# Two sparse feed-forward blocks around a chunked gated attention block

A Trainium2 kernel in raw Bass, and a series of changes to it. Each change is traced through the code, then its result is given.

The kernel runs three phases over 128-row tiles: a feed-forward block, an attention block with four-chunk recurrent state, and a second feed-forward block. Each engine has its own instruction stream, built from a list of stages with offsets, so that at step s a stage with offset k handles tile s + k. Data moves through SBUF buffers with two slots (`t.slot`) or four (`t.ring`), and through fixed PSUM banks. Ordering comes from explicit semaphores: `after` waits until a stage's counter covers a given tile, and `after_ring_dma` waits until a ring slot's DMA has added its 16. A lag in such a wait protects a slot that is about to be refilled.

## The inputs

The reference program's inputs, by name, type and shape:

~~~text
L0_attn_x: float32 [32, 512, 256]
L0_attn_Wq: float32 [256, 256]
L0_attn_Wk: float32 [256, 256]
L0_attn_Wv: float32 [256, 256]
L0_attn_Wf: float32 [256, 256]
L0_attn_g_norm_w: float32 [64]
L0_attn_Wo: float32 [256, 256]
L0_ffn_m1: float32 [256, 64]
L0_ffn_m2: float32 [64, 16, 64]
L0_ffn_mb: float32 [16, 64]
L0_ffn_w1: float32 [256, 16, 64]
L0_ffn_w2: float32 [64, 16, 256]
L0_ffn_b2: float32 [256]
~~~

## The kernel

This version passes the check below. Parts that the changes do not touch are left out, as marked.

~~~python
from contextlib import ExitStack
import concourse.bass as bass
from concourse import mybir
P = 128
BLOCK = 32
class Tile:
    def __init__(self, n0, base, tiles, i=None, unroll=2):
        self.n = n0 if i is None else i * unroll + n0
        self.row = self.n - base
        self.slot = n0 % 2
        self.half = n0 // 2 if i is None else i * (unroll // 2) + n0 // 2
        self.ring = n0 % 4
        self.chunk = (n0 - base) % 4
        self.quarter = n0 // 4 if i is None else i * (unroll // 4) + n0 // 4
        self.seq = (n0 - base) // 4 if i is None else i * (unroll // 4) + (n0 - base) // 4
        self.last = base + tiles
    def has(self, lag):
        return not isinstance(self.n, int) or 0 <= self.n - lag < self.last
def after(eng, sem, tile, lag=0):
    if tile.has(lag):
        eng.wait_ge(sem, tile.n + (1 - lag))
def after_dma(eng, sems, tile, lag=0):
    if tile.has(lag):
        eng.wait_ge(sems[tile.slot], tile.half * 16 + 16 * (1 - lag // 2))
def after_ring_dma(eng, sems, tile, lag=0):
    if tile.has(lag):
        back, ring = divmod(tile.ring - lag, 4)
        eng.wait_ge(sems[ring], tile.quarter * 16 + 16 * (1 + back))
def after_moves(eng, sems, tile, lag=0):
    if tile.has(lag):
        eng.wait_ge(sems[tile.slot], (tile.half * 16 + 16 * (1 - lag // 2)) * (P // BLOCK))
# ... lines 32 to 62 left out
def build(nc, a, out, tiles, d_model, d_ff, d2, d_low, heads):
    f32, f16, bf16 = mybir.dt.float32, mybir.dt.float16, mybir.dt.bfloat16
    ALU = mybir.AluOpType
    ACT = mybir.ActivationFunctionType
    AX = mybir.AxisListType
    KD = d_model // P
    KF = d_ff // P
    GROUPS = d_ff // d2
    BANK = 512
    EPS = 1e-5
    S_LOW = 64.0
    S_UP = 64.0
    S_DOWN = 16.0
    FFN_SCALE = 0.5 / (S_UP * S_DOWN)
    FLOOR = -3.0e38
    FAR_BELOW = -(2.0 ** 40)
    S_ATT = 64.0
    HD = d_model // heads
    PAIRS = d_model // P
    CHUNKS = 4
    GATE = 1.0 / 8.0
    QK_SCALE = float(HD) ** -0.5
    MIDDLE = P // 2
    ctx = ExitStack()
    with ctx:
        def sb(name, shape, dt=f32):
            return ctx.enter_context(nc.sbuf_tensor(name, shape, dt))
        def sem(name):
            return ctx.enter_context(nc.semaphore(name))
        def pair(name):
            return [sem(f"{name}0"), sem(f"{name}1")]
        def four(name):
            return [sem(f"{name}{r}") for r in range(4)]
        banks = ctx.enter_context(nc.psum_tensor("banks", [P, 8 * BANK], f32))
        def bank(first, count=1):
            return banks[:, first * BANK:(first + count) * BANK]
# ... lines 99 to 140 left out
        MASKS = 5 + P // HD
# ... lines 142 to 160 left out
            def load(self, sp, t, src_t):
                after(sp, self.centred, t, lag=2)
                sp.dma_start(self.x[:, t.slot], src_t[t.row]).then_inc(self.loaded[t.slot], 16)
# ... lines 164 to 171 left out
            def aggregate(self, dve, t):
                if isinstance(t.n, int):
                    after(dve, self.stats_made, t)
                nc.vector.bn_aggr(self.moments[:, t.slot], self.stats_sb[:, t.slot]).then_inc(self.moments_made, 1)
# ... lines 176 to 191 left out
            def turn_blocks(self, dve, t):
                after(dve, self.normed, t)
                after(dve, self.low_made, t, lag=2)
                nc.vector.transpose(self.blocks[:, t.slot], self.xn[:, t.slot]).then_inc(self.blocks_turned, 1)
# ... lines 196 to 201 left out
            def high(self, act, t, read):
                after_moves(act, self.moved, t)
                after(act, read, t, lag=4)
                nc.scalar.activation(self.xT_hl[:, t.ring, 0], self.xT[:, t.slot], ACT.Copy
                                     ).then_inc(self.high_made, 1)
            def low(self, pool, t):
                after(pool, self.high_made, t)
                nc.gpsimd.tensor_tensor(self.xT_hl[:, t.ring, 1], self.xT[:, t.slot],
                                        self.xT_hl[:, t.ring, 0], ALU.subtract).then_inc(self.low_made, 1)
        norm = Norm("ffn", x_in)
        norm2 = Norm("att", x_out)
        with ExitStack() as staging:
            def st(name, shape, dt=f32):
                return staging.enter_context(nc.sbuf_tensor(name, shape, dt))
# ... lines 216 to 228 left out
            def moved_rows(w):
                return w.rearrange("(q k d) n -> k d q n", k=KD, d=BLOCK)
            def twice(m1):
                return m1.rearrange("p k (h l) -> p k h l", h=2)
            def load_low_rank_in(sp):
                for k in range(KD):
                    sp.dma_start(m1_f[:, k, 0, :], moved_rows(a["m1"])[k]).then_inc(loaded["m1"], 16)
# ... lines 236 to 252 left out
            def load_projection(n, w):
                def load(sp):
                    for k in range(KD):
                        sp.dma_start(wqkfv_f[:, k, n], moved_rows(a[w])[k]).then_inc(loaded["wqkfv"], 16)
                return load
            def load_out_weights(sp):
                for k in range(KD):
                    sp.dma_start(wo_f[:, k], moved_rows(a["Wo"])[k]).then_inc(loaded["wo"], 16)
                    sp.dma_start(g_f[:, k], a["g"].rearrange("(k d q a) -> k d q a", k=KD, q=1, a=1)[k].broadcast_to(
                        [BLOCK, P // BLOCK, 1])).then_inc(loaded["g"], 16)
# ... lines 263 to 280 left out
            def make_attention_consts(pool):
# ... lines 282 to 295 left out
                pool.wait_ge(masks_made, 4)
                nc.gpsimd.tensor_scalar(ramp16[:, :], tri_f[:, :], GATE, None, ALU.mult).then_inc(masks_made, 1)
                nc.gpsimd.memset(own_head[:, :], 0.0).then_inc(masks_zeroed, 1)
                pool.wait_ge(masks_zeroed, 4)
                for h in range(P // HD):
# ... lines 301 to 310 left out
            def round_up(act):
                act.wait_ge(loaded["w1"], 16 * KD)
                nc.scalar.activation(w1_hl[:, 0], w1_f[:, :, :], ACT.Copy, scale=S_UP).then_inc(highs_made, 1)
            def round_down(act):
                act.wait_ge(loaded["w2"], 32)
                nc.scalar.activation(w2_hl[:, 0], w2_f[:, :, :], ACT.Copy, scale=S_DOWN).then_inc(highs_made, 1)
                act.wait_ge(loaded["b2"], 16)
                nc.scalar.activation(half_b2[:, :], b2_f[:, :], ACT.Copy, scale=0.5).then_inc(highs_made, 1)
# ... lines 319 to 324 left out
            def set_ffn_consts(dve):
                nc.vector.memset(step[:, :, :], 0.0).then_inc(consts_set, 1)
                nc.vector.memset(m2_low_mb[d_low:P, :], 0.0).then_inc(consts_set, 1)
                nc.vector.memset(low_h1[d_low:P, :, :], S_LOW).then_inc(consts_set, 1)
            def rest_of_low_rank_in(dve):
                dve.wait_ge(highs_made, 1)
                for k in range(KD):
                    last = nc.vector.scalar_tensor_tensor(twice(m1_hl[:, 1])[:, k],
                                                          m1_f[:, k].broadcast_to([P, 2, d_low]), S_LOW,
                                                          twice(m1_hl[:, 0])[:, k], ALU.mult, ALU.subtract)
                last.then_inc(lows_made, 1)
            def first_parts_of_bias(dve):
                dve.wait_ge(loaded["mb"], 16)
                nc.vector.tensor_scalar(mb_parts[:, 0], mb_f[:, :], S_LOW, None, ALU.mult).then_inc(mb_chain, 1)
                dve.wait_ge(mb_chain, 1)
                nc.vector.scalar_tensor_tensor(mb_rest[:, 0], mb_f[:, :], S_LOW, mb_parts[:, 0],
                                               ALU.mult, ALU.subtract).then_inc(mb_chain, 1)
            def rest_of_low_rank_out(dve):
                dve.wait_ge(mb_chain, 2)
# ... lines 344 to 352 left out
            def rest_of_up(dve):
                dve.wait_ge(highs_made, 3)
                nc.vector.scalar_tensor_tensor(w1_hl[:, 1], w1_f[:, :, :], S_UP, w1_hl[:, 0],
                                               ALU.mult, ALU.subtract).then_inc(lows_made, 1)
            def rest_of_down(dve):
                dve.wait_ge(highs_made, 4)
                nc.vector.scalar_tensor_tensor(w2_hl[:, 1], w2_f[:, :, :], S_DOWN, w2_hl[:, 0],
                                               ALU.mult, ALU.subtract).then_inc(lows_made, 1)
            def scale_out_weights(dve):
                dve.wait_ge(loaded["wo"], 16 * KD)
                dve.wait_ge(loaded["g"], 16 * KD)
                nc.vector.tensor_tensor(wo_f[:, :, :], wo_f[:, :, :], g_f[:, :, :].broadcast_to([P, KD, d_model]),
                                        ALU.mult).then_inc(wo_scaled, 1)
            def rest_of_attention(dve):
                dve.wait_ge(highs_made, 6)
                nc.vector.scalar_tensor_tensor(wqkfv_hl[:, 1],
                                               wqkfv_f[:, :, :, :].rearrange("p k n d -> p k (n d)"), S_ATT,
                                               wqkfv_hl[:, 0], ALU.mult, ALU.subtract).then_inc(lows_made, 1)
                dve.wait_ge(highs_made, 7)
                nc.vector.scalar_tensor_tensor(wo_hl[:, 1], wo_f[:, :, :], S_ATT, wo_hl[:, 0],
                                               ALU.mult, ALU.subtract).then_inc(lows_made, 1)
        def three(dst, left, right, blocks):
            last = None
# ... lines 376 to 380 left out
        def first_only(prepare, eng):
            def stage(t):
                if isinstance(t.n, int) and t.n == 0:
                    prepare(eng)
            return stage
        def ffn_phase(src, dst, base, starts_at, low_ps, res_ps, projected=None):
            src_t = src.rearrange("(t p) d -> t p d", p=P)
            dst_t = dst.rearrange("(t p) d -> t p d", p=P)
            UNROLL, LONGEST_LAG = (4 if projected is not None else 8), 4
            D = d_model
            PER_BANK = BANK // P
# ... lines 392 to 394 left out
            def is_first(t):
                return isinstance(t.n, int) and t.row == 0
            def on_sync(sp):
                def load_residual(t):
                    after(sp, out_made, t, lag=2)
                    sp.dma_start(x_res[:, t.slot], src_t[t.row]).then_inc(res_loaded[t.slot], 16)
                def store(t):
                    after(sp, out_made, t)
                    sp.dma_start(dst_t[t.row], x_out[:, t.slot]).then_inc(out_stored[t.slot], 16)
                def store_projected(t):
                    after(sp, vf_scaled, t)
                    after(sp, swish_made, t)
                    sp.dma_start(projected[t.row], qkvf_out[:, t.slot, 0:3]).then_inc(qkvf_stored[t.slot], 16)
                def store_gates(t):
                    after(sp, S["gate_low"], t)
                    sp.dma_start(gates_by_tile[t.row], gates_out[:, t.ring]).then_inc(gates_stored[t.ring], 16)
                def begin():
                    if not in_first:
                        for s in range(2):
                            sp.wait_ge(att_stored[s], 16 * 16)
                def finish_stores():
                    if in_first:
                        for r in range(4):
                            sp.wait_ge(gates_stored[r], 16 * tiles // 4)
                    for s in range(2):
                        if in_first:
                            sp.wait_ge(qkvf_stored[s], 16 * tiles // 2)
                        sp.wait_ge(out_stored[s], 16 * (base + tiles) // 2)
# ... lines 423 to 436 left out
            def on_gpsimd(pool):
                def add_bias(t):
                    if is_first(t):
                        pool.wait_ge(highs_made, 5)
                    after_dma(pool, res_loaded, t)
                    nc.gpsimd.tensor_tensor(x_res[:, t.slot], x_res[:, t.slot], half_b2[:, :],
                                            ALU.add).then_inc(res_biased, 1)
                stages = [(add_bias, -1), (lambda t: norm.low(pool, t), 3), (lambda t: norm.centre(pool, t), 5)]
                def gate_low(t):
                    after(pool, S["gate_high"], t)
                    high_low = halves_of(gates_out[:, t.ring])
                    nc.gpsimd.tensor_tensor(high_low[:, 1], logsig[:, t.slot], high_low[:, 0], ALU.subtract
                                            ).then_inc(S["gate_low"], 1)
                if in_first:
                    stages += [(lambda t: norm2.low(pool, t), -4), (lambda t: norm2.centre(pool, t), -2), (gate_low, -7),
                               (first_only(make_attention_consts, pool), 0)]
                    return Phase(stages, tiles, base, UNROLL, LONGEST_LAG, starts_at,
                                 lambda: make_ffn_consts(pool))
                return Phase(stages, tiles, base, UNROLL, LONGEST_LAG, starts_at)
            def on_scalar(act):
                def mid_high(t):
                    after(act, mid_picked, t)
                    after(act, res_done, t, lag=2)
                    nc.scalar.activation(midT_hl[:, t.slot, 0], mid_ps[t.slot], ACT.Relu
                                         ).then_inc(mid_high_made, 1)
# ... lines 462 to 505 left out
            def on_vector(dve):
                groups = runmax[:, :].rearrange("p (g d) -> p g d", g=GROUPS)
                def first_max(t):
# ... lines 509 to 512 left out
                    nc.vector.tensor_tensor_scan(runmax[:, :], restart[:, :], logits_ps[:, :], FLOOR,
                                                 ALU.add, ALU.max).then_inc(runmax_made, 1)
                def reached(t):
                    after(dve, runmax_made, t)
                    nc.vector.tensor_tensor(step[:, :, 1:d2 + 1], groups,
                                            groups[:, :, d2 - 1:d2].broadcast_to([P, GROUPS, d2]),
                                            ALU.is_equal).then_inc(step_made, 1)
# ... lines 520 to 526 left out
                def mid_low(t):
                    after(dve, mid_high_made, t)
                    nc.vector.scalar_tensor_tensor(midT_hl[:, t.slot, 1], mid_ps[t.slot], 0.0,
                                                   midT_hl[:, t.slot, 0], ALU.max,
                                                   ALU.subtract).then_inc(mid_low_made, 1)
                def low_low(t):
                    after(dve, low_high_made, t)
                    nc.vector.tensor_tensor(low_hl[d_low:P, t.slot], low_ps[d_low:P, :],
                                            low_hl[d_low:P, t.slot], ALU.subtract).then_inc(low_low_made, 1)
                def finish(t):
# ... lines 537 to 541 left out
                    nc.vector.scalar_tensor_tensor(x_out[:, t.slot],
                                                   res_ps, FFN_SCALE,
                                                   x_res[:, t.slot], ALU.mult, ALU.add).then_inc(out_made, 1)
                def blocks_of_x1(t):
                    after(dve, norm.stats_made, t, lag=-8)
                    after(dve, norm2.stats_made, t, lag=-1)
                    norm2.turn_blocks(dve, t)
# ... lines 549 to 568 left out
            def on_tensor(pe):
                def mask_logits(t):
# ... lines 571 to 581 left out
                    for c in range(2):
# ... lines 583 to 585 left out
                        last = nc.tensor.matmul(logits_ps[:, cols], low_h1[:, t.slot], m2_low_mb[:, cols],
                                                start=False, stop=True)
                    last.then_inc(logits_done, 1)
                def up(t):
                    if is_first(t) and in_first:
# ... lines 591 to 607 left out
                def pick(t):
# ... lines 609 to 611 left out
                    for c in range(KF):
                        cols = slice(c * P, (c + 1) * P)
                        last = nc.tensor.matmul(mid_ps[t.slot][:, cols], unpicked[:, t.slot, cols],
                                                far_ident[:, :], start=False, stop=True,
                                                skip_group_check=True)
                    last.then_inc(mid_picked, 1)
                def low_rank(t):
                    if is_first(t) and in_first:
# ... lines 620 to 631 left out
                def down(t):
# ... lines 633 to 635 left out
                    elif is_first(t):
                        pe.wait_ge(S["o_raw_made"], tiles)
                        pe.wait_ge(S["att_res_added"], tiles)
                    after(pe, mid_low_made, t)
# ... lines 640 to 670 left out
        def attention_phase(src, projected, dst, starts_at):
# ... lines 672 to 674 left out
            D = d_model
# ... lines 676 to 701 left out
            state = fb("state", [P, 2, 2, PAIRS, P])
            state_sum = fb("state_sum", [P, 2, PAIRS, P])
            o_raw = fb("o_raw", [P, 2, D])
            o_sq = fb("o_sq", [P, 2, D])
            o_sum = fb("o_sum", [P, 2, heads])
            o_sum_eps = fb("o_sum_eps", [P, 2, heads])
            o_rms = fb("o_rms", [P, 2, heads])
            o_norm = fb("o_norm", [P, 2, D])
            o_blocks = fb("o_blocks", [P, 2, D])
            oT_32 = fb("oT_32", [P, 2, KD, P])
            oT = fb("oT", [P, 2, 2, KD, P], f16)
            o_moved = pair("o_moved")
            gates_loaded, mixed_loaded, qkv_loaded = four("gates_loaded"), four("mixed_loaded"), four("qkv_loaded")
            mixed_rows = gates_d[MIDDLE:tiles * P - MIDDLE].rearrange("(t p) n d -> t p n d", p=P)
            res_loaded, x_res, x_out = pair("att_res_loaded"), att_x_res, att_x_out
            def heads_of(ap):
                return ap.rearrange("p (h m) -> p h m", h=heads)
            def pairs_of(ap):
                return ap.rearrange("p (a c) -> p a c", a=PAIRS)
            def per_head(ap):
                return ap.rearrange("p (h a) -> p h a", a=1).broadcast_to([P, heads, HD])
            LATER = range(1, CHUNKS)
            EARLIER = range(0, CHUNKS - 1)
            def after_chunk(eng, sem, t, counted, lag=0):
                chunk = (t.chunk - lag) % CHUNKS
                if chunk in counted and t.has(lag):
                    seq = t.seq + (t.chunk - lag) // CHUNKS
                    eng.wait_ge(sem, seq * len(counted) + chunk - counted[0] + 1)
            def after_last_chunk(eng, sem, t, counted, lag):
                if (t.chunk - lag) % CHUNKS not in counted:
                    lag += 1
                after_chunk(eng, sem, t, counted, lag)
            def on_sync(sp):
                def load_gates(t):
                    after(sp, S["St_made"], t, lag=4)
                    sp.dma_start(gates[:, t.ring], gates_by_tile[t.row]).then_inc(gates_loaded[t.ring], 16)
                def load_mixed(t):
                    if t.chunk:
                        after_chunk(sp, S["decay_col_done"], t, LATER, lag=4)
                        sp.dma_start(mixed[:, t.ring], mixed_rows[t.row - 1, :, 0:1]
                                     ).then_inc(mixed_loaded[t.ring], 16)
                def load_qkv(t):
                    after(sp, S["o_done"], t, lag=4)
                    sp.dma_start(qkv[:, t.ring], projected[t.row]).then_inc(qkv_loaded[t.ring], 16)
                def load_residual(t):
                    after(sp, S["att_res_added"], t, lag=2)
                    sp.dma_start(x_res[:, t.slot], src_t[t.row]).then_inc(res_loaded[t.slot], 16)
                def store(t):
                    after(sp, S["att_res_added"], t)
                    sp.dma_start(dst_t[t.row], x_out[:, t.slot]).then_inc(att_stored[t.slot], 16)
                def move_o(t):
                    after(sp, S["o_turned"], t)
                    for b in range(P // BLOCK):
                        rows = slice(b * BLOCK, (b + 1) * BLOCK)
                        sp.dma_start(oT_32[:, t.slot, :, rows], o_blocks[rows, t.slot]).then_inc(o_moved[t.slot], 16)
                def begin():
                    for r in range(4):
                        sp.wait_ge(gates_stored[r], 16 * 8)
                    for s in range(2):
                        sp.wait_ge(qkvf_stored[s], 16 * 16)
                        sp.wait_ge(out_stored[s], 16 * 16)
                def finish_stores():
                    for s in range(2):
                        sp.wait_ge(att_stored[s], 16 * tiles // 2)
                return Phase([(load_residual, -4), (load_qkv, 2), (load_gates, 4), (load_mixed, 4), (store, -5),
                              (move_o, -3)],
                             tiles, base, UNROLL, LONGEST_LAG, starts_at, begin, finish_stores)
            def on_gpsimd(pool):
                def is_first(t):
                    return isinstance(t.n, int) and t.n == 0
                def own_decay(t):
                    if t.chunk:
                        after_chunk(pool, S["decay_rows_made"], t, LATER)
                        after_chunk(pool, S["Hk_made"], t, LATER, lag=4)
                        nc.gpsimd.tensor_tensor(
                            pairs_of(decay_own[:, t.ring]), pairs_of(decay_rows[:, t.ring]),
                            own_head[:, :].rearrange("p (a c) -> p a c", a=1).broadcast_to([P, PAIRS, P]),
                            ALU.mult).then_inc(S["decay_own_made"], 1)
                def weight(t):
                    after(pool, S["prob_made"], t)
                    after(pool, S["PtT_done"], t, lag=2)
                    nc.gpsimd.tensor_tensor(Pt[:, t.slot], prob[:, t.slot], expG[:, t.ring],
                                            ALU.mult).then_inc(S["Pt_made"], 1)
                def rms(t):
                    after(pool, S["o_sum_made"], t)
                    nc.gpsimd.tensor_tensor(o_sum_eps[:, t.slot], o_sum[:, t.slot],
                                            eps_sum_col[:, :].broadcast_to([P, heads]),
                                            ALU.add).then_inc(S["o_sum_eps_made"], 1)
                    after(pool, S["o_sum_eps_made"], t)
                    nc.gpsimd.tensor_tensor(o_rms[:, t.slot], o_sum_eps[:, t.slot],
                                            minus_half[:, :].broadcast_to([P, heads]),
                                            ALU.pow).then_inc(S["o_rms_made"], 1)
                    after(pool, S["o_rms_made"], t)
                    after(pool, S["o_turned"], t, lag=2)
                    nc.gpsimd.tensor_tensor(heads_of(o_norm[:, t.slot]), heads_of(o_raw[:, t.slot]),
                                            per_head(o_rms[:, t.slot]), ALU.mult).then_inc(S["o_norm_made"], 1)
                def o_low(t):
                    after(pool, S["o_high_made"], t)
                    nc.gpsimd.tensor_tensor(oT[:, t.slot, 1], oT_32[:, t.slot], oT[:, t.slot, 0], ALU.subtract
                                            ).then_inc(S["o_low_made"], 1)
                return Phase([(rms, -2), (weight, 0), (own_decay, 2), (o_low, -4)],
                             tiles, base, UNROLL, LONGEST_LAG, starts_at)
            def on_scalar(act):
                def exp_sums(t):
# ... lines 806 to 811 left out
                    if t.chunk:
# ... lines 813 to 817 left out
                        nc.scalar.activation(decay_col[:, t.ring], col_ps, ACT.Exp
                                             ).then_inc(S["decay_col_made"], 1)
                def evacuate_T(t):
                    after(act, S["T_done"], t)
                    after(act, S["B_done"], t, lag=4)
# ... lines 823 to 825 left out
                def softmax_exp(t):
                    after(act, S["minus_top_made"], t)
                    after(act, S["Pt_made"], t, lag=2)
                    after(act, S["inv_total_made"], t, lag=2)
                    for h in range(heads):
                        cols = slice(h * HD, (h + 1) * HD)
                        last = nc.scalar.activation(prob[:, t.slot, cols], logit[:, t.slot, cols], ACT.Exp,
                                                    bias=minus_top[:, t.slot, h:h + 1],
                                                    accum_out=total[:, t.slot, h:h + 1])
                    last.then_inc(S["prob_made"], 1)
                def evacuate_PtT(t):
                    after(act, S["PtT_done"], t)
                    after(act, S["o_done"], t, lag=2)
                    nc.scalar.activation(PtT[:, t.slot], pairs_of(PtT_ps), ACT.Copy).then_inc(S["PtT_made"], 1)
                def square(t):
                    after(act, S["o_raw_made"], t)
                    after(act, S["o_sum_made"], t, lag=2)
                    nc.scalar.activation(o_sq[:, t.slot], o_raw[:, t.slot], ACT.Square
                                         ).then_inc(S["o_sq_made"], 1)
                def o_high(t):
                    after_moves(act, o_moved, t)
                    after(act, S["proj_done"], t, lag=2)
                    nc.scalar.activation(oT[:, t.slot, 0], oT_32[:, t.slot], ACT.Copy
                                         ).then_inc(S["o_high_made"], 1)
                return Phase([(evacuate_PtT, -1), (evacuate_T, 1), (square, -2),
                               (softmax_exp, 0), (o_high, -4), (exp_sums, 2)],
                             tiles, base, UNROLL, LONGEST_LAG, starts_at)
            def on_vector(dve):
                def make_St(t):
                    after(dve, S["expnG_made"], t)
                    after_ring_dma(dve, gates_loaded, t)
                    after(dve, S["o_done"], t, lag=4)
                    nc.vector.scalar_tensor_tensor(St[:, t.ring], gates[:, t.ring, 1], 1.0, expnG[:, t.slot],
                                                   ALU.subtract, ALU.mult, reverse0=True
                                                   ).then_inc(S["St_made"], 1)
                def mask_AB(t):
                    if isinstance(t.n, int) and t.n == 0:
# ... lines 863 to 870 left out
                    nc.vector.tensor_tensor(
                        masked[:, t.slot, :, which].rearrange("p z b (a t) -> p z (b a) t", a=PAIRS),
                        pair_ps[:, :, which].rearrange("p z b (a t) -> p z (b a) t", a=PAIRS),
                        causal[:, :].rearrange("p (z b t) -> p z b t", z=1, b=1
                                               ).broadcast_to([P, 2, count * PAIRS, P]),
                        ALU.mult).then_inc(S["AB_masked"], 1)
                def scale_logits(t):
                    after(dve, S["L_done"], t)
                    after(dve, S["expG_made"], t)
# ... lines 880 to 886 left out
                def invert_totals(t):
                    after(dve, S["prob_made"], t)
                    nc.vector.reciprocal(inv_total[:, t.slot], total[:, t.slot]
                                         ).then_inc(S["inv_total_made"], 1)
                def add_states(t):
# ... lines 892 to 899 left out
                                                ).then_inc(S["state_sum_made"], 1)
                    else:
                        nc.vector.tensor_copy(state_sum[:, :, :, :], update).then_inc(S["state_sum_made"], 1)
                def decay_Hk(t):
                    if t.chunk:
                        after_chunk(dve, S["decay_own_made"], t, LATER)
                        after_chunk(dve, S["state_sum_made"], t, EARLIER, lag=1)
                        after(dve, S["L_done"], t, lag=2)
                        nc.vector.tensor_tensor(state[:, t.slot, 0], state_sum[:, 0],
                                                pairs_of(decay_own[:, t.ring]), ALU.mult
                                                ).then_inc(S["Hk_made"], 1)
                def decay_Hv(t):
                    if t.chunk:
                        after_chunk(dve, S["decay_col_made"], t, LATER)
                        after_chunk(dve, S["state_sum_made"], t, EARLIER, lag=1)
                        after(dve, S["o_done"], t, lag=2)
                        for a in range(PAIRS):
                            last = nc.vector.scalar_tensor_tensor(
                                state[:, t.slot, 1, a], state_sum[:, 1, a], decay_col[:, t.ring, a:a + 1],
                                own_head[:, :], ALU.mult, ALU.mult)
                        last.then_inc(S["Hv_made"], 1)
                def divide_o(t):
                    after(dve, S["o_done"], t)
                    after(dve, S["inv_total_made"], t)
                    after(dve, S["o_norm_made"], t, lag=2)
                    nc.vector.tensor_tensor(heads_of(o_raw[:, t.slot]), heads_of(o_ps),
                                            per_head(inv_total[:, t.slot]), ALU.mult
                                            ).then_inc(S["o_raw_made"], 1)
                def sum_squares(t):
                    after(dve, S["o_sq_made"], t)
                    nc.vector.tensor_reduce(o_sum[:, t.slot], heads_of(o_sq[:, t.slot]), AX.X, ALU.add
                                            ).then_inc(S["o_sum_made"], 1)
                def turn_o(t):
                    after(dve, S["o_norm_made"], t)
                    after(dve, S["o_low_made"], t, lag=2)
                    nc.vector.transpose(o_blocks[:, t.slot], o_norm[:, t.slot]).then_inc(S["o_turned"], 1)
                def finish(t):
                    after(dve, S["proj_done"], t)
                    after_dma(dve, res_loaded, t)
                    after_dma(dve, att_stored, t, lag=2)
                    nc.vector.scalar_tensor_tensor(x_out[:, t.slot], out_ps, HD ** 0.5 / S_ATT,
                                                   x_res[:, t.slot], ALU.mult, ALU.add
                                                   ).then_inc(S["att_res_added"], 1)
                return Phase([(divide_o, -2), (decay_Hv, 0), (sum_squares, -2), (scale_logits, 0),
                               (mask_AB, 1, 2), (finish, -5), (add_states, 0), (decay_Hk, 1), (turn_o, -3),
                               (invert_totals, 0), (make_St, 2)],
                             tiles, base, UNROLL, LONGEST_LAG, starts_at)
            def on_tensor(pe):
                def is_first(t):
                    return isinstance(t.n, int) and t.n == 0
                def transpose_kSt(t):
                    if is_first(t):
                        pe.wait_ge(runmax_made, tiles)
                    after_ring_dma(pe, qkv_loaded, t)
                    after(pe, S["St_made"], t)
                    after(pe, S["T_made"], t, lag=1)
                    for n, rows in enumerate((qkv[:, t.ring, 1], St[:, t.ring])):
                        for a in range(PAIRS):
                            at = (n * PAIRS + a) * P
                            last = nc.tensor.transpose(bank_T[:, at:at + P], rows[:, a * P:(a + 1) * P],
                                                       ident32[:, :])
                    last.then_inc(S["T_done"], 1)
                def head_products(which, left, right, done):
                    for z in range(2):
                        rows = slice(z * HD, (z + 1) * HD)
                        for a in range(PAIRS):
                            last = nc.tensor.matmul(pair_ps[:, z, which, a * P:(a + 1) * P],
                                                    left(rows, a), right(rows, a), start=True, stop=True)
                    last.then_inc(done, 1)
                def products_A(t):
                    if is_first(t):
# ... lines 971 to 975 left out
                def products_B(t):
                    after(pe, S["PtT_made"], t)
                    pe.wait_ge(S["AB_masked"], t.n + 2)
                    head_products(1, lambda r, a: kT_StT[r, t.ring, 1, a], lambda r, a: PtT[r, t.slot, a],
                                  S["B_done"])
                def with_state(t, dst, left, which, made, inner, right, done):
                    after_chunk(pe, made, t, LATER)
                    for a in range(PAIRS):
                        if t.chunk:
                            nc.tensor.matmul(dst[:, a * P:(a + 1) * P], left[:, a],
                                             state[:, t.slot, which, a], start=True, stop=True)
                        for z in range(2):
                            at = a * P + z * HD
                            last = nc.tensor.matmul(dst[:, at:at + HD], inner[:, z, a * P:(a + 1) * P],
                                                    right[:, at:at + HD], start=(t.chunk == 0),
                                                    stop=True,
                                                    skip_group_check=True)
                    last.then_inc(done, 1)
                def logits(t):
                    after(pe, S["AB_masked"], t)
                    after_last_chunk(pe, S["decay_col_made"], t, LATER, lag=-1)
                    after(pe, S["logit_made"], t, lag=1)
                    with_state(t, L_ps, pairs_of(qkv[:, t.ring, 0]), 0, S["Hk_made"], masked[:, t.slot, :, 0],
                               St[:, t.ring], S["L_done"])
                def read_out(t):
                    if is_first(t):
                        pe.wait_ge(swish_made, tiles)
                    pe.wait_ge(S["AB_masked"], t.n + 3)
                    after(pe, S["o_raw_made"], t, lag=1)
                    after(pe, S["att_res_added"], t, lag=4)
                    with_state(t, o_ps, PtT[:, t.slot], 1, S["Hv_made"], masked[:, t.slot, :, 1],
                               qkv[:, t.ring, 2], S["o_done"])
                def update_states(t):
                    if t.chunk < CHUNKS - 1:
                        after_last_chunk(pe, S["state_sum_made"], t, EARLIER, lag=1)
                        k, v = qkv[:, t.ring, 1], qkv[:, t.ring, 2]
                        for n, (left, right) in enumerate(((k, St[:, t.ring]), (St[:, t.ring], v))):
                            for a in range(PAIRS):
                                cols = slice(a * P, (a + 1) * P)
                                at = (n * PAIRS + a) * P
                                last = nc.tensor.matmul(bank_state[:, at:at + P], left[:, cols], right[:, cols],
                                                        start=True, stop=True)
                        last.then_inc(S["update_done"], 1)
                def log_gate_sums(t):
                    if is_first(t):
                        pe.wait_ge(masks_made, MASKS)
# ... lines 1022 to 1029 left out
                    if t.chunk:
                        after_ring_dma(pe, mixed_loaded, t)
                        between = halves_of(mixed[:, t.ring])
                        for part in range(2):
                            last = nc.tensor.matmul(decay_ps, ones16[:, :], between[:, part],
                                                    start=(part == 0), stop=(part == 1))
                    last.then_inc(S["G_done"], 1)
                    if t.chunk:
                        after(pe, S["logit_made"], t, lag=2)
                        after_last_chunk(pe, S["decay_col_made"], t, LATER, lag=1)
                        for a in range(PAIRS):
                            for part in range(2):
                                last = nc.tensor.matmul(col_ps[:, a:a + 1],
                                                        between[:, part, a * P:(a + 1) * P], ones16[:, 0:1],
                                                        start=(part == 0), stop=(part == 1))
                        last.then_inc(S["decay_col_done"], 1)
                def project_out(t):
                    if is_first(t):
# ... lines 1048 to 1054 left out
                def transpose_Pt(t):
                    after(pe, S["Pt_made"], t)
                    after(pe, S["PtT_made"], t, lag=1)
                    for a in range(PAIRS):
                        last = nc.tensor.transpose(PtT_ps[:, a * P:(a + 1) * P], Pt[:, t.slot, a * P:(a + 1) * P],
                                                   ident32[:, :])
                    last.then_inc(S["PtT_done"], 1)
                return Phase([(transpose_kSt, 1), (logits, 0), (products_A, 1),
                              (products_B, -1), (project_out, -5), (update_states, 0), (log_gate_sums, 2),
# ... lines 1064 to 1068 left out
        swish_made, vf_scaled = sem("swish_made"), sem("vf_scaled")
        qkvf_stored, qkvf_ps = pair("qkvf_stored"), bank(7)
        gates_stored = four("gates_stored")
        def halves_of(gates):
            return gates[:, 0].bitcast(f16).rearrange("p (n d) -> p n d", n=2)
        S = {n: sem(n) for n in (
            "gate_abs", "gate_exp", "gate_ln", "gate_logsig", "gate_high", "gate_low",
            "G_done", "expG_made", "expnG_made", "decay_rows_made", "decay_own_made",
            "decay_col_done", "decay_col_made", "St_made", "T_done", "T_made",
            "A_done", "B_done", "AB_masked", "L_done", "logit_made", "minus_top_made", "prob_made",
            "inv_total_made", "Pt_made", "PtT_done", "PtT_made",
            "update_done", "state_sum_made", "Hk_made", "Hv_made",
            "o_done", "o_raw_made", "o_sq_made", "o_sum_made", "o_sum_eps_made", "o_rms_made",
            "o_norm_made", "o_turned", "o_high_made", "o_low_made",
            "proj_done", "att_res_added")}
        low_done, low_high_made = sem("low_done"), sem("low_high_made")
        low_h1_made, low_low_made = sem("low_h1_made"), sem("low_low_made")
        logits_done, runmax_made, step_made = sem("logits_done"), sem("runmax_made"), sem("step_made")
        unpicked_made, mid_picked = sem("unpicked_made"), sem("mid_picked")
        mid_high_made, mid_low_made = sem("mid_high_made"), sem("mid_low_made")
        res_done, res_biased, out_made = sem("res_done"), sem("res_biased"), sem("out_made")
        x1 = nc.dram_tensor("x1", [tiles * P, d_model], f32, kind="Internal").ap()
        x2 = nc.dram_tensor("x2", [tiles * P, d_model], f32, kind="Internal").ap()
        projected = nc.dram_tensor("projected", [tiles, P, 3, d_model], f32, kind="Internal").ap()
        gates_d = nc.dram_tensor("gates_d", [tiles * P, 2, d_model], f32, kind="Internal").ap()
        gates_by_tile = gates_d.rearrange("(t p) n d -> t p n d", p=P)
        ATTENTION_AT = tiles + 3
        SECOND_AT = ATTENTION_AT + tiles + 3
# ... lines 1097 to 1103 left out
            def _(sp):
                flow(sp, sync_1(sp), sync_2(sp), sync_3(sp))
            @block.gpsimd
            def _(pool):
                flow(pool, gpsimd_1(pool), gpsimd_2(pool), gpsimd_3(pool))
            @block.scalar
            def _(act):
                flow(act, scalar_1(act), scalar_2(act), scalar_3(act))
            @block.vector
            def _(dve):
                flow(dve, vector_1(dve), vector_2(dve), vector_3(dve))
            @block.tensor
            def _(pe):
                flow(pe, tensor_1(pe), tensor_2(pe), tensor_3(pe))
INPUTS = {
# ... lines 1119 to 1122 left out
def kernel(**inputs):
# ... lines 1124 to 1129 left out
    for short, name in INPUTS.items():
# ... lines 1131 to 1135 left out
        a[short] = nc.dram_tensor(f"in_{name}", arr.shape, _mybir.dt.from_np(arr.dtype), kind="ExternalInput").ap()
# ... lines 1137 to 1139 left out
    out = nc.dram_tensor("out", (tokens, d_model), _mybir.dt.float32, kind="ExternalOutput").ap()
# ... lines 1141 to 1144 left out
~~~

## The check

Each version is built for the chip and then run in the instruction-level simulator with its race detector on. The run must end, and the outputs must be finite and agree with the reference within bounds. A version can fail by a data race (a PSUM bank conflict among them), a semaphore race, a deadlock, NaN or inf, wrong values, a read of memory that it has not written, or a refusal by the build. The simulator fills memory that was never written with NaN and refuses most reads of bytes that still belong to an earlier tile.

## Change 1, to the kernel above

~~~diff
--- before.py
+++ after.py
@@ -711,7 +711,8 @@
             oT_32 = fb("oT_32", [P, 2, KD, P])
             oT = fb("oT", [P, 2, 2, KD, P], f16)
             o_moved = pair("o_moved")
-            gates_loaded, mixed_loaded, qkv_loaded = four("gates_loaded"), four("mixed_loaded"), four("qkv_loaded")
+            gates_loaded, mixed_loaded = four("gates_loaded"), four("mixed_loaded")
+            qk_loaded, v_loaded = four("qk_loaded"), four("v_loaded")
             mixed_rows = gates_d[MIDDLE:tiles * P - MIDDLE].rearrange("(t p) n d -> t p n d", p=P)
             res_loaded, x_res, x_out = pair("att_res_loaded"), att_x_res, att_x_out
             def heads_of(ap):
@@ -740,9 +741,12 @@
                         after_chunk(sp, S["decay_col_done"], t, LATER, lag=4)
                         sp.dma_start(mixed[:, t.ring], mixed_rows[t.row - 1, :, 0:1]
                                      ).then_inc(mixed_loaded[t.ring], 16)
-                def load_qkv(t):
+                def load_qk(t):
+                    after(sp, S["G_done"], t, lag=2)
+                    sp.dma_start(qkv[:, t.ring, 0:2], projected[t.row, :, 0:2]).then_inc(qk_loaded[t.ring], 16)
+                def load_v(t):
                     after(sp, S["o_done"], t, lag=4)
-                    sp.dma_start(qkv[:, t.ring], projected[t.row]).then_inc(qkv_loaded[t.ring], 16)
+                    sp.dma_start(qkv[:, t.ring, 2], projected[t.row, :, 2]).then_inc(v_loaded[t.ring], 16)
                 def load_residual(t):
                     after(sp, S["att_res_added"], t, lag=2)
                     sp.dma_start(x_res[:, t.slot], src_t[t.row]).then_inc(res_loaded[t.slot], 16)
@@ -763,7 +767,7 @@
                 def finish_stores():
                     for s in range(2):
                         sp.wait_ge(att_stored[s], 16 * tiles // 2)
-                return Phase([(load_residual, -4), (load_qkv, 2), (load_gates, 4), (load_mixed, 4), (store, -5),
+                return Phase([(load_residual, -4), (load_qk, 3), (load_v, 2), (load_gates, 4), (load_mixed, 4), (store, -5),
                               (move_o, -3)],
                              tiles, base, UNROLL, LONGEST_LAG, starts_at, begin, finish_stores)
             def on_gpsimd(pool):
@@ -837,17 +841,20 @@
                     after(act, S["PtT_done"], t)
                     after(act, S["o_done"], t, lag=2)
                     nc.scalar.activation(PtT[:, t.slot], pairs_of(PtT_ps), ACT.Copy).then_inc(S["PtT_made"], 1)
-                def square(t):
+                def square_sums(t):
                     after(act, S["o_raw_made"], t)
-                    after(act, S["o_sum_made"], t, lag=2)
-                    nc.scalar.activation(o_sq[:, t.slot], o_raw[:, t.slot], ACT.Square
-                                         ).then_inc(S["o_sq_made"], 1)
+                    after(act, S["o_sum_eps_made"], t, lag=2)
+                    for h in range(heads):
+                        cols = slice(h * HD, (h + 1) * HD)
+                        last = nc.scalar.activation(o_sq[:, t.slot, cols], o_raw[:, t.slot, cols], ACT.Square,
+                                                    accum_out=o_sum[:, t.slot, h:h + 1])
+                    last.then_inc(S["o_sum_made"], 1)
                 def o_high(t):
                     after_moves(act, o_moved, t)
                     after(act, S["proj_done"], t, lag=2)
                     nc.scalar.activation(oT[:, t.slot, 0], oT_32[:, t.slot], ACT.Copy
                                          ).then_inc(S["o_high_made"], 1)
-                return Phase([(evacuate_PtT, -1), (evacuate_T, 1), (square, -2),
+                return Phase([(evacuate_PtT, -1), (evacuate_T, 1), (square_sums, -2),
                                (softmax_exp, 0), (o_high, -4), (exp_sums, 2)],
                              tiles, base, UNROLL, LONGEST_LAG, starts_at)
             def on_vector(dve):
@@ -909,6 +916,8 @@
                                                 pairs_of(decay_own[:, t.ring]), ALU.mult
                                                 ).then_inc(S["Hk_made"], 1)
                 def decay_Hv(t):
+                    if isinstance(t.n, int) and t.n == 0:
+                        nc.vector.memset(state[:, :, 1], 0.0)
                     if t.chunk:
                         after_chunk(dve, S["decay_col_made"], t, LATER)
                         after_chunk(dve, S["state_sum_made"], t, EARLIER, lag=1)
@@ -940,7 +949,7 @@
                     nc.vector.scalar_tensor_tensor(x_out[:, t.slot], out_ps, HD ** 0.5 / S_ATT,
                                                    x_res[:, t.slot], ALU.mult, ALU.add
                                                    ).then_inc(S["att_res_added"], 1)
-                return Phase([(divide_o, -2), (decay_Hv, 0), (sum_squares, -2), (scale_logits, 0),
+                return Phase([(divide_o, -2), (decay_Hv, 0), (scale_logits, 0),
                                (mask_AB, 1, 2), (finish, -5), (add_states, 0), (decay_Hk, 1), (turn_o, -3),
                                (invert_totals, 0), (make_St, 2)],
                              tiles, base, UNROLL, LONGEST_LAG, starts_at)
@@ -950,7 +959,7 @@
                 def transpose_kSt(t):
                     if is_first(t):
                         pe.wait_ge(runmax_made, tiles)
-                    after_ring_dma(pe, qkv_loaded, t)
+                    after_ring_dma(pe, qk_loaded, t)
                     after(pe, S["St_made"], t)
                     after(pe, S["T_made"], t, lag=1)
                     for n, rows in enumerate((qkv[:, t.ring, 1], St[:, t.ring])):
@@ -1006,6 +1015,7 @@
                     with_state(t, o_ps, PtT[:, t.slot], 1, S["Hv_made"], masked[:, t.slot, :, 1],
                                qkv[:, t.ring, 2], S["o_done"])
                 def update_states(t):
+                    after_ring_dma(pe, v_loaded, t)
                     if t.chunk < CHUNKS - 1:
                         after_last_chunk(pe, S["state_sum_made"], t, EARLIER, lag=1)
                         k, v = qkv[:, t.ring, 1], qkv[:, t.ring, 2]
@@ -1078,7 +1088,7 @@
             "A_done", "B_done", "AB_masked", "L_done", "logit_made", "minus_top_made", "prob_made",
             "inv_total_made", "Pt_made", "PtT_done", "PtT_made",
             "update_done", "state_sum_made", "Hk_made", "Hv_made",
-            "o_done", "o_raw_made", "o_sq_made", "o_sum_made", "o_sum_eps_made", "o_rms_made",
+            "o_done", "o_raw_made", "o_sum_made", "o_sum_eps_made", "o_rms_made",
             "o_norm_made", "o_turned", "o_high_made", "o_low_made",
             "proj_done", "att_res_added")}
         low_done, low_high_made = sem("low_done"), sem("low_high_made")
~~~

The change loads q and k apart from v under separate semaphores, zeroes `state[:, :, 1]` at the first tile, and moves the per-head sums of squares into ScalarE's accumulating `square_sums`. Two things are to be checked: whether `G_done` at lag 2 implies that every read of the reused q and k slot has finished, and whether every read of `qkv[:, t.ring, 2]` follows a `v_loaded` wait.

`after(sp, S["G_done"], t, lag=2)` asks for n - 1 increments at tile n, so `log_gate_sums` of tile n-2 has passed. At offset 2 that is TensorE step n-4. `logits` and `update_states`, at offset 0 and earlier in the list, handle tile n-4 in that same step. `transpose_kSt` and `products_A`, at offset 1, handled it in step n-5. The Trainium skill's page "TensorE: Matmul & The Clock Gate" states that matmuls start and complete in program order. The increment therefore follows every one of these uses of slot n mod 4.

`update_states` begins with `after_ring_dma(pe, v_loaded, t)`, ahead of `if t.chunk < CHUNKS - 1:`, so TensorE passes this wait in step n for all four chunks, and in the first three then reads v. The other reader is `read_out`. It multiplies `masked[:, t.slot, :, 1]`, the masked form of what `products_B` puts in `pair_ps`, and `products_B` at offset -1 runs in step n+1. Both reads of v stand behind the wait in one stream.

The `memset` has no `then_inc`, but `add_states` of tile 0 follows it in VectorE step 0, and `decay_Hv` of tile 1 waits for that stage's `state_sum_made` >= 1. In `square_sums`, `o_sum_eps_made` at lag 2 shows that `rms` has read the `o_sum` slot.

Verdict: it passes the check.

Result: the version passed the check.

## Change 2, on top of change 1

~~~diff
--- before.py
+++ after.py
@@ -742,7 +742,7 @@
                         sp.dma_start(mixed[:, t.ring], mixed_rows[t.row - 1, :, 0:1]
                                      ).then_inc(mixed_loaded[t.ring], 16)
                 def load_qk(t):
-                    after(sp, S["G_done"], t, lag=2)
+                    after(sp, S["o_done"], t, lag=5)
                     sp.dma_start(qkv[:, t.ring, 0:2], projected[t.row, :, 0:2]).then_inc(qk_loaded[t.ring], 16)
                 def load_v(t):
                     after(sp, S["o_done"], t, lag=4)
@@ -922,10 +922,12 @@
                         after_chunk(dve, S["decay_col_made"], t, LATER)
                         after_chunk(dve, S["state_sum_made"], t, EARLIER, lag=1)
                         after(dve, S["o_done"], t, lag=2)
-                        for a in range(PAIRS):
-                            last = nc.vector.scalar_tensor_tensor(
-                                state[:, t.slot, 1, a], state_sum[:, 1, a], decay_col[:, t.ring, a:a + 1],
-                                own_head[:, :], ALU.mult, ALU.mult)
+                        for z in range(2):
+                            own = slice(z * HD, (z + 1) * HD)
+                            last = nc.vector.tensor_tensor(
+                                state[own, t.slot, 1, :, own], state_sum[own, 1, :, own],
+                                decay_col[own, t.ring].rearrange("p (a c) -> p a c", c=1).broadcast_to([HD, PAIRS, HD]),
+                                ALU.mult)
                         last.then_inc(S["Hv_made"], 1)
                 def divide_o(t):
                     after(dve, S["o_done"], t)
@@ -934,10 +936,6 @@
                     nc.vector.tensor_tensor(heads_of(o_raw[:, t.slot]), heads_of(o_ps),
                                             per_head(inv_total[:, t.slot]), ALU.mult
                                             ).then_inc(S["o_raw_made"], 1)
-                def sum_squares(t):
-                    after(dve, S["o_sq_made"], t)
-                    nc.vector.tensor_reduce(o_sum[:, t.slot], heads_of(o_sq[:, t.slot]), AX.X, ALU.add
-                                            ).then_inc(S["o_sum_made"], 1)
                 def turn_o(t):
                     after(dve, S["o_norm_made"], t)
                     after(dve, S["o_low_made"], t, lag=2)
~~~

The change makes `load_qk` wait on `o_done` at lag 5, computes `decay_Hv` per diagonal head block without `own_head`, and deletes the unused `sum_squares`. Two things are to be checked: whether `o_done` at lag 5 implies that `logits` and `update_states` have finished with the q and k slot being refilled, and whether the blocks of `state` that `decay_Hv` skips are zero whenever `read_out` reads them.

At tile n the new wait asks for `o_done` >= n + 1 - 5, the `read_out` of tile n-5. Tile 4 is the first to refill a slot, the one that tile 0 used. There `tile.has(lag)` tests 4 - 5 = -1 and no wait is emitted; the threshold would be 0 in any case. SP issues this `load_qk` in step 1. The nearest wait ahead of it in SP's attention stages is that of `load_gates` for tile 4, in step 0: one `St_made`, raised by `make_St` of tile 0 in VectorE step -2.

`update_states` of tile 0 is in TensorE step 0. It reads k from `qkv[:, t.ring, 1]` on the strength of `qk_loaded[0]` >= 16 from `transpose_kSt`, which tile 0's own load satisfies. Tile 4's k may already be landing there, so read and write are unordered.

The skipped blocks of `state` are in order: `nc.vector.memset(state[:, :, 1], 0.0)` clears both slots at tile 0, and `decay_Hv` writes only `[own, t.slot, 1, :, own]`. The kernel fails on k.

Verdict: it fails with a data race.

Result: the version failed with a data race.

~~~text
RaceCondition: Single-core race (core 0)
READ(qkv) without proper synchronization with prior op WRITE(qkv) that updates qk_loaded0 to 32, but this READ only waited on qk_loaded0 >= 16. The prior op is SDMA packets on HWDGE queue of SP (qSPDynamicHW) engines 0,1,2,3,4,5,6,7,8,9,10,11,12,13,14,15 (#1698 on engine 0).
Prior Instruction I-707 :  SP DMACopy out=[dt.float32@qkv_set:[[3072, 128], [1, 512]]] in=[dt.float32@projected_set+393216:[[768, 128], [1, 512]]] queue=qSPDynamicHW mode=Copy oob_is_err=True cce_op=AluOpType.bypass single_packet=False ant_dge_precooked=True  update:S[qk_loaded0]+=16
[cut]
~~~

## Change 3, to the kernel above

~~~diff
--- before.py
+++ after.py
@@ -913,10 +913,12 @@
                         after_chunk(dve, S["decay_col_made"], t, LATER)
                         after_chunk(dve, S["state_sum_made"], t, EARLIER, lag=1)
                         after(dve, S["o_done"], t, lag=2)
-                        for a in range(PAIRS):
-                            last = nc.vector.scalar_tensor_tensor(
-                                state[:, t.slot, 1, a], state_sum[:, 1, a], decay_col[:, t.ring, a:a + 1],
-                                own_head[:, :], ALU.mult, ALU.mult)
+                        for z in range(2):
+                            own = slice(z * HD, (z + 1) * HD)
+                            last = nc.vector.tensor_tensor(
+                                state[own, t.slot, 1, :, own], state_sum[own, 1, :, own],
+                                decay_col[own, t.ring].rearrange("p (a c) -> p a c", c=1).broadcast_to([HD, PAIRS, HD]),
+                                ALU.mult)
                         last.then_inc(S["Hv_made"], 1)
                 def divide_o(t):
                     after(dve, S["o_done"], t)
~~~

The change replaces the `own_head`-masked, full-width multiplies in `decay_Hv` with two `tensor_tensor` calls that write only each head's diagonal block of `state`. Two things are to be checked: whether the broadcast of `decay_col` scales each row and pair by the same factor as before, and whether every element of `state[:, t.slot, 1]` that `read_out` multiplies has been written with its right value.

`decay_col[own, t.ring]` holds one value per row and pair. Rearranged with c=1 and broadcast to `[HD, PAIRS, HD]`, it gives row p of pair a one factor across all HD columns. The old scalar operand `decay_col[:, t.ring, a:a + 1]` gave that row the same factor. The diagonal blocks get the right product.

For each pair, `state[:, t.slot, 1, a]` is 128 by 128. The removed `scalar_tensor_tensor` wrote all of it, and `own_head`, cleared by `nc.gpsimd.memset(own_head[:, :], 0.0)`, supplied the zeros between the two heads. With HD at 64, the new calls write two 64 by 64 blocks, 8192 of 16384 elements. `decay_Hk` writes index 0, not 1.

When `t.chunk` is nonzero, `with_state` hands the whole of `state[:, t.slot, which, a]` to the matmul, and `read_out` passes `which` as 1. Tile 1 is the first such tile. Its matmul contracts over all 128 rows and takes in the unwritten half; on a chip, stale bytes would leak from one head's rows into the other's columns.

Verdict: it reads memory that it has not written, or goes out of bounds.

Result: the version read memory that it had not written, or went out of bounds.

~~~text
RuntimeError: Attempt to read data for sbuf tensor state (id: 89) accessed memory that's partially uninitialized
~~~

## Change 4, on top of change 1

~~~diff
--- before.py
+++ after.py
@@ -711,8 +711,7 @@
             oT_32 = fb("oT_32", [P, 2, KD, P])
             oT = fb("oT", [P, 2, 2, KD, P], f16)
             o_moved = pair("o_moved")
-            gates_loaded, mixed_loaded = four("gates_loaded"), four("mixed_loaded")
-            qk_loaded, v_loaded = four("qk_loaded"), four("v_loaded")
+            gates_loaded, mixed_loaded, qkv_loaded = four("gates_loaded"), four("mixed_loaded"), four("qkv_loaded")
             mixed_rows = gates_d[MIDDLE:tiles * P - MIDDLE].rearrange("(t p) n d -> t p n d", p=P)
             res_loaded, x_res, x_out = pair("att_res_loaded"), att_x_res, att_x_out
             def heads_of(ap):
@@ -741,12 +740,9 @@
                         after_chunk(sp, S["decay_col_done"], t, LATER, lag=4)
                         sp.dma_start(mixed[:, t.ring], mixed_rows[t.row - 1, :, 0:1]
                                      ).then_inc(mixed_loaded[t.ring], 16)
-                def load_qk(t):
-                    after(sp, S["G_done"], t, lag=2)
-                    sp.dma_start(qkv[:, t.ring, 0:2], projected[t.row, :, 0:2]).then_inc(qk_loaded[t.ring], 16)
-                def load_v(t):
+                def load_qkv(t):
                     after(sp, S["o_done"], t, lag=4)
-                    sp.dma_start(qkv[:, t.ring, 2], projected[t.row, :, 2]).then_inc(v_loaded[t.ring], 16)
+                    sp.dma_start(qkv[:, t.ring], projected[t.row]).then_inc(qkv_loaded[t.ring], 16)
                 def load_residual(t):
                     after(sp, S["att_res_added"], t, lag=2)
                     sp.dma_start(x_res[:, t.slot], src_t[t.row]).then_inc(res_loaded[t.slot], 16)
@@ -767,7 +763,7 @@
                 def finish_stores():
                     for s in range(2):
                         sp.wait_ge(att_stored[s], 16 * tiles // 2)
-                return Phase([(load_residual, -4), (load_qk, 3), (load_v, 2), (load_gates, 4), (load_mixed, 4), (store, -5),
+                return Phase([(load_residual, -4), (load_qkv, 2), (load_gates, 4), (load_mixed, 4), (store, -5),
                               (move_o, -3)],
                              tiles, base, UNROLL, LONGEST_LAG, starts_at, begin, finish_stores)
             def on_gpsimd(pool):
@@ -934,10 +930,6 @@
                     nc.vector.tensor_tensor(heads_of(o_raw[:, t.slot]), heads_of(o_ps),
                                             per_head(inv_total[:, t.slot]), ALU.mult
                                             ).then_inc(S["o_raw_made"], 1)
-                def sum_squares(t):
-                    after(dve, S["o_sq_made"], t)
-                    nc.vector.tensor_reduce(o_sum[:, t.slot], heads_of(o_sq[:, t.slot]), AX.X, ALU.add
-                                            ).then_inc(S["o_sum_made"], 1)
                 def turn_o(t):
                     after(dve, S["o_norm_made"], t)
                     after(dve, S["o_low_made"], t, lag=2)
@@ -959,7 +951,7 @@
                 def transpose_kSt(t):
                     if is_first(t):
                         pe.wait_ge(runmax_made, tiles)
-                    after_ring_dma(pe, qk_loaded, t)
+                    after_ring_dma(pe, qkv_loaded, t)
                     after(pe, S["St_made"], t)
                     after(pe, S["T_made"], t, lag=1)
                     for n, rows in enumerate((qkv[:, t.ring, 1], St[:, t.ring])):
@@ -1015,7 +1007,6 @@
                     with_state(t, o_ps, PtT[:, t.slot], 1, S["Hv_made"], masked[:, t.slot, :, 1],
                                qkv[:, t.ring, 2], S["o_done"])
                 def update_states(t):
-                    after_ring_dma(pe, v_loaded, t)
                     if t.chunk < CHUNKS - 1:
                         after_last_chunk(pe, S["state_sum_made"], t, EARLIER, lag=1)
                         k, v = qkv[:, t.ring, 1], qkv[:, t.ring, 2]
~~~

The change returns to one `load_qkv` transfer per tile under `qkv_loaded`, drops the `v_loaded` wait, and deletes the unused `sum_squares`. Two things are to be checked: whether `o_done` at lag 4 covers every reader of the `qkv` slot being refilled, and whether the `qkv_loaded` wait in `transpose_kSt` precedes every read of that tile's q, k and v.

`after(sp, S["o_done"], t, lag=4)` asks for n - 3 increments at tile n, so `read_out` of tile n-4, the slot's previous owner, is done. `read_out` needs the masked product B, which `products_B` at offset -1 makes in TensorE step n-3. For tile n-4, `transpose_kSt` and `products_A` ran in step n-5, and `logits` and `update_states` in step n-4. All come earlier in the same stream. The Trainium skill's page "TensorE: Matmul & The Clock Gate" has matmuls complete in program order, so that increment closes every one of these reads.

`load_qkv` moves all three planes of `projected[t.row]` in one transfer and adds 16 to `qkv_loaded[t.ring]`. `transpose_kSt` of tile n waits for `tile.quarter * 16 + 16` in step n-1. `products_A` follows it in that step's list, `logits` and `update_states` come in step n, and `read_out` comes after `products_B` in step n+1. One wait precedes them all. `sum_squares` stood in no stage list; `square_sums` fills `o_sum`.

Verdict: it passes the check.

Result: the version passed the check.

## Change 5, on top of change 4

~~~diff
--- before.py
+++ after.py
@@ -918,12 +918,16 @@
                         after_chunk(dve, S["decay_col_made"], t, LATER)
                         after_chunk(dve, S["state_sum_made"], t, EARLIER, lag=1)
                         after(dve, S["o_done"], t, lag=2)
-                        for a in range(PAIRS):
-                            last = nc.vector.scalar_tensor_tensor(
-                                state[:, t.slot, 1, a], state_sum[:, 1, a], decay_col[:, t.ring, a:a + 1],
-                                own_head[:, :], ALU.mult, ALU.mult)
+                        for z in range(2):
+                            own = slice(z * HD, (z + 1) * HD)
+                            last = nc.vector.tensor_tensor(
+                                state[own, t.slot, 1, :, own], state_sum[own, 1, :, own],
+                                decay_col[own, t.ring].rearrange("p (a c) -> p a c", c=1).broadcast_to([HD, PAIRS, HD]),
+                                ALU.mult)
                         last.then_inc(S["Hv_made"], 1)
                 def divide_o(t):
+                    if isinstance(t.n, int) and t.n == 0:
+                        nc.vector.memset(state[:, :, 1], 0.0)
                     after(dve, S["o_done"], t)
                     after(dve, S["inv_total_made"], t)
                     after(dve, S["o_norm_made"], t, lag=2)
~~~

The change computes `decay_Hv` per diagonal head block without `own_head`, and adds a first-tile `memset` of `state[:, :, 1]` in `divide_o`, alongside the one in `decay_Hv`. Two things are to be checked: whether the blocks `decay_Hv` skips are zero when `read_out` first reads `state`, and whether the `memset` in `divide_o` touches no `decay_Hv` result that `read_out` still needs.

The `memset` in `decay_Hv` runs for tile 0 in VectorE step 0 and clears both slots of `state[:, :, 1]`. Tile 0 has `t.chunk` 0, so the first `read_out` to use `state` is tile 1's, and the new calls write only `[own, t.slot, 1, :, own]`. The skipped blocks are zero by then.

`divide_o` has offset -2 and heads the list, so its `memset` for tile 0 is issued in step 2, over both slots and without a `then_inc`. `decay_Hv` of tile 2 comes next in that step and writes slot 0. It waits for `decay_col_made` >= 2, `state_sum_made` >= 2 from `add_states` in steps 0 and 1, and `o_done` >= 1 from `read_out` of tile 0. None of these counts follows from the `memset`, so two writes to the same bytes are unordered.

There is a second fault. Slot 1 holds tile 1's result, and its `read_out` needs `AB_masked` >= 4, raised later in step 2, so it would find zeros. That surfaces only in the outputs; the race is met at `decay_Hv`.

Verdict: it fails with a data race.

Result: the version failed with a data race.

~~~text
RaceCondition: Single-core race (core 0)
WRITE(state) without proper synchronization with prior op WRITE(state) which is DVE instruction #1701, but this WRITE is only synchronized with DVE instructions through #1696.
Prior Instruction I-5674 : DVE Memset out=[dt.float32@state_set+256:[[1024, 128], [512, 2], [1, 256]]] mode=Const constant=0 
Current Instruction I-5681 : DVE TensorTensor wait:S[o_done]>=1 out=[dt.float32@state_set+256:[[1024, 64], [128, 2], [1, 64]]] in=[dt.float32@state_sum_set+256:[[512, 64], [128, 2], [1, 64]], dt.float32@decay_col_set+4:[[8, 64], [1, 2], [0, 64]]] op=AluOpType.mult 
~~~
